# A change to a kernel

A Trainium2 kernel in Tile. Each change is traced through the code before it is run; then its result is given, and at the end why.

## The inputs

From the reference program:

~~~python
kernel_name = 'mk_decoder_postln_d1_seqx_r4_1c490b'
~~~

The reference program's inputs, by name, type and shape:

~~~text
x: float32 [16, 256, 512]
fside_S2_0: float32 [256]
ctx_2048: float32 [16, 256, 512]
L0_attn_w_norm: float32 [512]
L0_attn_W_in: float32 [2576, 512]
L0_attn_w_conv: float32 [1024, 1, 4]
L0_attn_dt_bias: float32 [16]
L0_attn_A_log: float32 [16]
L0_attn_W_h2i: float32 [1024, 16]
L0_attn_W_out: float32 [512, 1024]
L0_xattn_k: float32 [32, 512]
L0_ffn_W: float32 [512, 512]
L0_ffn_b: float32 [512]
L0_ffn_lora_A: float32 [8, 16, 512]
L0_ffn_lora_B: float32 [8, 512, 16]
L0_ffn_gate_w: float32 [8, 512]
L0_ffn_gate_b: float32 [8]
~~~

## The kernel

This version passes the check below.

~~~python
from contextlib import ExitStack
import concourse.bass as bass
import concourse.tile as tile
from concourse import mybir
from concourse.masks import make_identity
from concourse._compat import with_exitstack
F32 = mybir.dt.float32
AF = mybir.ActivationFunctionType
ALU = mybir.AluOpType
AX = mybir.AxisListType
PSUM = bass.MemoryType.PSUM
P = 128
B, S, D = 16, 256, 512
KD = D // P
NTOK = B * S
DI = 1024
NI = DI // P
H1, NST = 16, 16
HT = H1 * NST // P
HH = P // NST
RMS_EPS = 1.1920929e-07
LN_EPS = 1e-05
GT = 512
TT = GT // P
GB = GT // S
NH = 8
HX = S // NH
NL = D // P
NE, R = 8, 16
HP = P // 2
BLOCKS_IN, SWAPPED_IN = (0, 1, 2, 3), (1, 3)
BLOCKS_OUT, SWAPPED_OUT = (1, 0, 3, 2), (2, 3)
PAIRS = ((2, 0), (3, 0), (3, 1), (2, 1), (1, 0), (3, 2))
QUADRANTS = (
    (2, 0, 0), (0, 0, 1), (3, 1, 0), (1, 1, 1),
    (0, 0, 0), (2, 0, 1), (1, 1, 0), (3, 1, 1),
    (3, 0, 0), (1, 0, 1), (2, 1, 0), (0, 1, 1),
)
ER = NE * R
def layer_norm_stats(nc, pool, nhalf, src, tag):
    st = pool.tile([P, 6], F32, tag=f"st_{tag}", name=f"st_{tag}")
    nc.vector.bn_stats(st, src)
    mv = pool.tile([P, 2], F32, tag=f"mv_{tag}", name=f"mv_{tag}")
    nc.vector.bn_aggr(mv, st)
    ve = pool.tile([P, 1], F32, tag=f"ve_{tag}", name=f"ve_{tag}")
    nc.vector.tensor_scalar_add(ve, mv[:, 1:2], LN_EPS)
    rs = pool.tile([P, 1], F32, tag=f"rs_{tag}", name=f"rs_{tag}")
    nc.gpsimd.tensor_tensor(rs, ve, nhalf[:, 0:1], ALU.pow)
    return mv, rs
@with_exitstack
def decoder_kernel(
    ctx: ExitStack,
    tc: tile.TileContext,
    x,
    xT,
    ctxT,
    skip,
    toep,
    w_norm,
    Wxi,
    Wz,
    Wbc,
    WdtT,
    w_conv,
    dt_bias,
    A_log,
    Wh2iT,
    WoutT,
    WffnT,
    b_ffn,
    WglT,
    gate_b,
    loraB,
    out,
):
    nc = tc.nc
    const = ctx.enter_context(tc.tile_pool(name="const", bufs=1))
    ident = const.tile([P, P], F32, name="ident")
    make_identity(nc, ident)
    nhalf = const.tile([P, TT], F32, name="nhalf")
    nc.gpsimd.memset(nhalf, -0.5)
    ctx.enter_context(tc.manual_schedule())
    dram = ctx.enter_context(tc.tile_pool(name="dram", bufs=1, space=bass.MemoryType.DRAM))
    SH = S // P
    first = [dram.tile([B, P, D], F32, name=f"first{i}") for i in range(SH)]
    wp = ctx.enter_context(tc.tile_pool(name="w", bufs=1))
    big = ctx.enter_context(tc.tile_pool(name="big", bufs=2))
    q2 = ctx.enter_context(tc.tile_pool(name="q2", bufs=2))
    q3 = ctx.enter_context(tc.tile_pool(name="q3", bufs=3))
    ps_t = ctx.enter_context(tc.tile_pool(name="ps_t", bufs=2, space=PSUM))
    ps_s = ctx.enter_context(tc.tile_pool(name="ps_s", bufs=2, space=PSUM))
    NQ, BQ = 2, B // 2
    def load_T(h):
        both = big.tile([P, NQ * NL * BQ * NH * NH + 10 * P], F32, tag="big", name="kv")
        kv, T = both[:, 0 : NQ * NL * BQ * NH * NH], both[:, NQ * NL * BQ * NH * NH :]
        T = T.rearrange("p (k l) -> p k l", l=P)
        nc.sync.dma_start(T, toep[h])
        return kv.rearrange("p (q k b j i) -> p q (k b) j i", q=NQ, k=NL, j=NH, i=NH), T
    def load_c(h):
        cT = q3.tile([P, NQ, 6, BQ * NH], F32, tag="cT", name="cT")
        nc.sync.dma_start(cT, ctxT[h])
        return cT
    def load_v(h):
        vn = q3.tile([P, D], F32, tag="vn", name="vn", bufs=1)
        sh, hs = divmod(h, P // NH)
        nc.sync.dma_start(vn, first[sh][:, hs * NH : (hs + 1) * NH, :])
        return vn
    def turned_v(vn):
        tr = ps_t.tile([P, NL, P], F32, tag="tr", name="tr")
        for k, blk in enumerate(BLOCKS_IN):
            nc.tensor.transpose(tr[:, k, :], vn[:, blk * P : (blk + 1) * P], ident)
        vT = q2.tile([P, NQ, NL, BQ * NH], F32, tag="vT", name="vT")
        nc.scalar.copy(
            vT.rearrange("p q k t -> p k q t"), tr.rearrange("p k (q t) -> p k q t", q=NQ)
        )
        return vT
    def products(vT, cT, kv, q):
        full = [P, NL * BQ // 2, NH, NH]
        for k in (0, NL // 2):
            blks = slice(k, k + NL // 2)
            last = nc.vector.tensor_tensor(
                kv[:, q, k * BQ : (k + NL // 2) * BQ],
                vT[:, q, blks].rearrange("p k (b i) -> p (k b) i", i=NH).unsqueeze(2)
                .to_broadcast(full),
                cT[:, q, 1 + k : 1 + k + NL // 2].rearrange("p k (b j) -> p (k b) j", j=NH).unsqueeze(3)
                .to_broadcast(full),
                ALU.mult,
            )
        return last
    with ExitStack() as s1:
        w1 = s1.enter_context(tc.tile_pool(name="w1", bufs=1))
        xp = s1.enter_context(tc.tile_pool(name="x1", bufs=2 * TT))
        p1 = s1.enter_context(tc.tile_pool(name="p1", bufs=1))
        p2 = s1.enter_context(tc.tile_pool(name="p2", bufs=2))
        gp = s1.enter_context(tc.tile_pool(name="gp", bufs=NI))
        ps_mm = s1.enter_context(tc.tile_pool(name="ps_mm", bufs=4, space=PSUM))
        xg = x.rearrange("b (c p) d -> (b c) p d", p=P)
        xTg = xT.rearrange("(k p) n -> p k n", p=P)
        NG = NTOK // GT
        def load_x(g):
            xs = []
            for t in range(TT):
                xt = xp.tile([P, D], F32, tag="xt", name="xt")
                nc.sync.dma_start(xt, xg[g * TT + t])
                xs.append(xt)
            return xs
        xnT = p1.tile([P, KD, GT], F32, name="xnT")
        Xs = {
            "11": xnT[:, 0:2, 0:S],
            "12": xnT[:, 0:2, S:],
            "21": xnT[:, 2:4, 0:S],
            "22": xnT[:, 2:4, S:],
        }
        XT = p1.tile([P, 4, 2, S], F32, name="XT")
        for i in range(4):
            Xs[f"T{i + 1}"] = XT[:, i]
        def load_xT(g, queue):
            queue.dma_start(xnT, xTg[:, :, g * GT : (g + 1) * GT])
        A11, A12, A22, S3, S1, S2, S4 = range(7)
        def token_sums(eng):
            eng.tensor_tensor(Xs["T1"], Xs["12"], Xs["11"], ALU.subtract)
            eng.tensor_tensor(Xs["T2"], Xs["22"], Xs["T1"], ALU.subtract)
            eng.tensor_tensor(Xs["T3"], Xs["22"], Xs["12"], ALU.subtract)
            eng.tensor_tensor(Xs["T4"], Xs["21"], Xs["T2"], ALU.subtract)
        def weight_sums(eng, w, p):
            eng.tensor_tensor(w[:, p, S1], w[:, p, S3], w[:, p, A22], ALU.add)
            eng.tensor_tensor(w[:, p, S2], w[:, p, S1], w[:, p, A11], ALU.subtract)
            eng.tensor_tensor(w[:, p, S3], w[:, p, A11], w[:, p, S3], ALU.subtract)
            eng.tensor_tensor(w[:, p, S4], w[:, p, A12], w[:, p, S2], ALU.subtract)
        xs_next = load_x(0)
        wn = wp.tile([P, KD], F32, name="wn")
        nc.scalar.dma_start(wn, w_norm.rearrange("(k p) -> p k", p=P))
        load_xT(0, nc.scalar)
        w_xi = big.tile([P, NI // 2, 7, 2, P], F32, tag="big", name="w_xi")
        for p in range(NI // 2):
            nc.sync.dma_start(w_xi[:, p, 0:4], Wxi[:, p])
        wc = w1.tile([P, NI, 4], F32, name="wc")
        nc.sync.dma_start(wc, w_conv.rearrange("(c p) o k -> p c (o k)", p=P))
        w_dt = w1.tile([P, KD, 2 * H1], F32, name="w_dt")
        nc.sync.dma_start(w_dt, WdtT.rearrange("(k p) t -> p k t", p=P))
        dtb = w1.tile([P, H1], F32, name="dtb")
        nc.sync.dma_start(dtb, dt_bias.partition_broadcast(P))
        expA = w1.tile([P, H1], F32, name="expA")
        nc.sync.dma_start(expA, A_log.partition_broadcast(P))
        w_z = big.tile([P, NI // 2, 7, 2, P], F32, tag="big", name="w_z")
        for p in range(NI // 2):
            nc.sync.dma_start(w_z[:, p, 0:4], Wz[:, p])
        w_bc = w1.tile([P, 2, 7, 2, P], F32, name="w_bc")
        nc.sync.dma_start(w_bc[:, :, 0:4], Wbc)
        w_h = w1.tile([P, 2, P], F32, name="w_h")
        nc.gpsimd.memset(w_h, 0.0)
        for q in range(4):
            nc.sync.dma_start(
                w_h[32 * q : 32 * q + H1],
                Wh2iT.rearrange("h (cc q i) -> q h cc i", q=4, i=P)[q],
            )
        w_o = w1.tile([P, NI, D], F32, name="w_o")
        nc.sync.dma_start(w_o, WoutT.rearrange("(c p) d -> p c d", p=P))
        xis = [p1.tile([P, GB, S + 3], F32, name=f"xi{i}") for i in range(4)]
        for t in xis:
            nc.gpsimd.memset(t[:, :, 0:3], 0.0)
        mean = w1.tile([P, 2, NST], F32, name="mean")
        nc.gpsimd.memset(mean, 0.0)
        nc.gpsimd.memset(mean[0:64, 0, :], 1.0 / 64)
        nc.gpsimd.memset(mean[64:128, 1, :], 1.0 / 64)
        sel = w1.tile([P, HT, 4, 2 * H1], F32, name="sel")
        nc.gpsimd.memset(sel, 0.0)
        def bank():
            return ps_mm.tile([P, 512], F32, tag="mm", name="mm")
        def product(ps, w, p, a, b, start=False, stop=False, upon=False):
            for kc in range(2):
                nc.tensor.matmul(
                    ps,
                    w[:, p, a, kc, :],
                    Xs[b][:, kc, :],
                    start=start and kc == 0,
                    stop=stop and kc == 1,
                    skip_group_check=upon,
                )
        def first_products(w, p, third):
            al, be = [
                ps_s.tile([P, 512], F32, tag="s", name="s") if third else bank() for _ in range(2)
            ]
            product(al[:, 0:S], w, p, A11, "11", start=True)
            product(al[:, S:], w, p, S2, "T2", stop=True)
            product(be[:, 0:S], w, p, S1, "T1", start=True)
            product(be[:, S:], w, p, S3, "T3", stop=True)
            return al, be
        def first_sums(al, be, to):
            u = p2.tile([P, S], F32, tag="u", name="u", bufs=3)
            nc.scalar.copy(u, al[:, 0:S])
            nc.vector.tensor_tensor(u, u, al[:, S:], ALU.add)
            nc.vector.tensor_tensor(to[3], u, be[:, S:], ALU.add)
            nc.vector.tensor_tensor(to[3], to[3], be[:, 0:S], ALU.add)
            return u
        def last_products(al, be, w, p):
            product(al[:, 0:S], w, p, A12, "21", upon=True)
            product(be[:, 0:S], w, p, S4, "22", upon=True)
            product(be[:, S:], w, p, A22, "T4", upon=True)
        def last_sums(al, be, u, to, func):
            nc.scalar.activation(to[0], al[:, 0:S], func)
            nc.vector.tensor_tensor(to[1], u, be[:, 0:S], ALU.add)
            nc.vector.tensor_tensor(to[2], u, be[:, S:], ALU.add)
        def rms(xs):
            ss = p2.tile([P, TT], F32, tag="ss", name="ss")
            for t in range(TT):
                sq = p2.tile([P, D], F32, tag="acc", name="sq", bufs=6)
                nc.scalar.activation(sq, xs[t], AF.Square, accum_out=ss[:, t : t + 1])
            ms = p2.tile([P, TT], F32, tag="ms", name="ms")
            nc.vector.tensor_scalar(ms, ss, 1.0 / D, RMS_EPS, ALU.mult, ALU.add)
            rstd = p2.tile([P, TT], F32, tag="rstd", name="rstd")
            nc.gpsimd.tensor_tensor(rstd, ms, nhalf, ALU.pow)
            return rstd
        def along_tokens(rstd):
            ps = ps_t.tile([P, GT], F32, tag="tr", name="rt")
            for t in range(TT):
                nc.tensor.matmul(
                    ps[:, t * P : (t + 1) * P],
                    rstd[:, t : t + 1].to_broadcast([P, P]),
                    ident,
                    start=True,
                    stop=True,
                )
            return ps
        def normed(rt):
            for kc in range(KD):
                nc.vector.scalar_tensor_tensor(
                    xnT[:, kc, :], xnT[:, kc, :], wn[:, kc : kc + 1], rt, ALU.mult, ALU.mult
                )
        bcs = [P, TT, H1]
        def dt_heads():
            d32 = ps_t.tile([P, P], F32, tag="tr", name="d32")
            for kc in range(KD):
                for q in range(TT):
                    nc.tensor.matmul(
                        d32[32 * q : 32 * (q + 1), :],
                        w_dt[:, kc, :],
                        xnT[:, kc, q * P : (q + 1) * P],
                        start=(kc == 0),
                        stop=(kc == KD - 1),
                    )
            dsb = p1.tile([P, P], F32, tag="dsb", name="dsb")
            nc.scalar.copy(dsb, d32)
            return dsb
        def widened(src, ht):
            wide = p2.tile([P, TT, HH, NST], F32, tag="wide", name="wide")
            nc.gpsimd.tensor_copy(
                wide,
                src[:, :, ht * HH : (ht + 1) * HH]
                .unsqueeze(3)
                .to_broadcast([P, TT, HH, NST]),
            )
            return wide
        def small(name):
            return p1.tile(bcs, F32, tag=name, name=name)
        def decays(dsb):
            dtok = ps_t.tile([P, TT, 2 * H1], F32, tag="tr", name="dtok")
            nc.tensor.transpose(dtok.rearrange("p t h -> p (t h)"), dsb, ident)
            dt, ab, e = small("dt"), small("ab"), small("e")
            nc.vector.tensor_tensor(
                dt, dtok[:, :, 0:H1], dtb.unsqueeze(1).to_broadcast(bcs), ALU.add
            )
            nc.vector.tensor_scalar(ab, dt, -1.0, None, ALU.mult)
            nc.vector.tensor_tensor(ab, ab, dt, ALU.max)
            nc.scalar.activation(e, ab, AF.Exp, scale=-1.0)
            yield
            u1, lg = small("u1"), small("lg")
            nc.vector.tensor_scalar_add(u1, e, 1.0)
            nc.scalar.activation(lg, u1, AF.Ln)
            yield
            same = small("same")
            nc.vector.tensor_scalar(same, u1, 1.0, None, ALU.is_equal)
            nc.vector.tensor_tensor(lg, lg, same, ALU.add)
            nc.vector.tensor_scalar_add(u1, u1, -1.0)
            nc.vector.tensor_tensor(u1, u1, same, ALU.add)
            nc.vector.reciprocal(u1, u1)
            nc.vector.tensor_tensor(lg, lg, u1, ALU.mult)
            nc.vector.tensor_tensor(lg, lg, e, ALU.mult)
            nc.vector.tensor_scalar(dt, dt, 0.0, None, ALU.max)
            nc.vector.tensor_tensor(dt, dt, lg, ALU.add)
            dA = small("dA")
            nc.vector.tensor_tensor(dA, dt, expA.unsqueeze(1).to_broadcast(bcs), ALU.mult)
            nc.scalar.activation(dA, dA, AF.Exp, scale=-1.0)
            dts[:] = [dt, dA]
            wides[:] = [widened(dt, 0), widened(dA, 0)]
            yield
        dts, wides = [], []
        def spread(wide):
            ps = ps_t.tile([P, GT], F32, tag="tr", name="bc")
            for t in range(TT):
                nc.tensor.transpose(
                    ps[:, t * P : (t + 1) * P],
                    wide[:, t].rearrange("p h n -> p (h n)"),
                    ident,
                )
            return ps
        for ht in range(HT):
            for q in range(4):
                nc.vector.tensor_reduce(
                    sel[:, ht, q, ht * HH : (ht + 1) * HH],
                    ident.rearrange("p (h n) -> p h n", n=NST),
                    AX.X,
                    ALU.add,
                )
        normed(along_tokens(rms(xs_next)))
        weight_sums(nc.gpsimd, w_xi, 0)
        token_sums(nc.vector)
        weight_sums(nc.gpsimd, w_xi, 1)
        nc.scalar.activation(expA, expA, AF.Exp)
        for p in range(NI // 2):
            weight_sums(nc.gpsimd, w_z, p)
        for p in range(2):
            weight_sums(nc.gpsimd, w_bc, p)
        def with_identity(w):
            for k, blk in enumerate(BLOCKS_OUT):
                own = w[:, k, blk * P : (blk + 1) * P]
                if blk in SWAPPED_OUT:
                    for a, b in ((0, HP), (HP, 0)):
                        half = own[:, a : a + HP]
                        nc.vector.tensor_tensor(half, half, ident[:, b : b + HP], ALU.add)
                else:
                    nc.vector.tensor_tensor(own, own, ident, ALU.add)
        def centred(w, cols):
            ps = ps_t.tile([P, 512], F32, tag="tr", name="mw")
            for kc in range(KD):
                nc.tensor.matmul(
                    ps[:, 0:cols], share, w[:, kc, :], start=(kc == 0), stop=(kc == KD - 1)
                )
            for kc in range(KD):
                nc.vector.tensor_tensor(w[:, kc, :], w[:, kc, :], ps[:, 0:cols], ALU.subtract)
        heads = {}
        for g in range(NG):
            xs = xs_next
            more = g + 1 < NG
            if more:
                xs_next = load_x(g + 1)
            else:
                cTs = [load_c(0), load_c(1)]
            accs, zs, silus = [], [], []
            def places(kind, p):
                if kind == "x":
                    two = [t[:, :, 3:] for t in (xis[2 * p % 4], xis[2 * p % 4 + 1])]
                    return [t[:, b, :] for t in two for b in range(GB)]
                if kind == "z":
                    two = [gp.tile([P, GT], F32, tag="zs", name="zs") for _ in range(2)]
                    zs.extend(two)
                else:
                    two = [p2.tile([P, GT], F32, tag=kind, name=kind) for _ in range(2)]
                    (Bs if kind == "b" else Cs).extend(two)
                return [t[:, b * S : (b + 1) * S] for t in two for b in range(GB)]
            Bs, Cs = [], []
            def mixed(c):
                xi = xis[c % 4]
                acc = p2.tile([P, GB, S], F32, tag="acc", name="acc", bufs=6)
                nc.vector.tensor_scalar(acc, xi[:, :, 3:], wc[:, c, 3:4], None, ALU.mult)
                for k in range(2, -1, -1):
                    nc.vector.scalar_tensor_tensor(
                        acc, xi[:, :, k : k + S], wc[:, c, k : k + 1], acc, ALU.mult, ALU.add
                    )
                accs.append(acc)
                silus.append(acc)
            def head_means(ht):
                xm = ps_t.tile([P, GT], F32, tag="tr", name="xm")
                for q in range(4):
                    nc.tensor.matmul(
                        xm[32 * q : 32 * (q + 1), :],
                        mean.rearrange("p h n -> p (h n)"),
                        accs[4 * ht + q].rearrange("p b s -> p (b s)"),
                        start=True,
                        stop=True,
                    )
                m = p2.tile([P, GT], F32, tag="acc", name="m", bufs=6)
                nc.scalar.copy(m, xm)
                return m
            def states(ht, m, dtS, dAS):
                nc.vector.tensor_tensor(m, m, dtS, ALU.mult)
                nc.vector.tensor_tensor(Bs[ht], Bs[ht], m, ALU.mult)
                for b in range(GB):
                    one = Bs[ht][:, b * S : (b + 1) * S]
                    nc.vector.tensor_tensor_scan(
                        one, dAS[:, b * S : (b + 1) * S], one, 0.0, ALU.mult, ALU.add
                    )
            def outputs(ht):
                nc.vector.tensor_tensor(Bs[ht], Bs[ht], Cs[ht], ALU.mult)
            kinds = {"x": w_xi, "z": w_z, "b": w_bc, "c": w_bc}
            order = [("x", 0), ("z", 0), ("x", 1), ("x", 2), ("z", 1), ("x", 3)]
            if g == 0:
                order = [("x", 0), ("x", 1), ("z", 0), ("x", 2), ("z", 1), ("x", 3)]
            order += [("b", 0), ("c", 1), ("z", 2), ("z", 3)]
            before = None
            def finish_products():
                kind, p, al, be, u, to = before
                last_products(al, be, kinds[kind], p)
            def finish_sums():
                kind, p, al, be, u, to = before
                last_sums(al, be, u, to, AF.Silu if kind == "z" else AF.Copy)
                ready, silus[:] = silus[:], []
                for acc in ready:
                    nc.scalar.activation(acc, acc, AF.Silu)
                if kind == "x":
                    mixed(2 * p)
                    mixed(2 * p + 1)
                if kind == "z":
                    nc.scalar.activation(to[1], to[1], AF.Silu)
                    nc.scalar.activation(zs[2 * p + 1], zs[2 * p + 1], AF.Silu)
            for i, (kind, p) in enumerate(order):
                if g == 1 and i == 2:
                    with_identity(w_f)
                if g == 1 and i in (5, 6):
                    centred(*((w_f, D), (w_gl, NE + ER))[i - 5])
                if i == 6:
                    ms = [head_means(0)]
                if i == 7:
                    spreads = [spread(w) for w in wides]
                    wides = [widened(d, 1) for d in dts]
                al, be = first_products(kinds[kind], p, i % 3 == 0)
                if i == 8:
                    ms.append(head_means(1))
                    dtS = spread(wides[0])
                if i == 9:
                    yps = ps_t.tile([P, GT], F32, tag="tr", name="yps")
                    for ht in range(HT):
                        nc.tensor.matmul(
                            yps,
                            sel[:, ht].rearrange("p q h -> p (q h)"),
                            Bs[ht],
                            start=(ht == 0),
                            stop=(ht == HT - 1),
                        )
                if before is not None:
                    finish_products()
                if i == 8:
                    dAS = spread(wides[1])
                to = places(kind, p)
                u = first_sums(al, be, to)
                if i == 9:
                    yT = p2.tile([P, GT], F32, tag="wide", name="yT")
                    nc.scalar.copy(yT, yps)
                if before is not None:
                    finish_sums()
                if i == 7:
                    states(0, ms[0], *spreads)
                if i == 8:
                    outputs(0)
                    states(1, ms[1], dtS, dAS)
                    outputs(1)
                    if more:
                        rstd = rms(xs_next)
                before = (kind, p, al, be, u, to)
                if g == 0 and i < 2:
                    weight_sums(nc.vector, w_xi, 2 + i)
                if g == 0:
                    if i == 1:
                        parts = decays(dt_heads())
                    if 1 <= i <= 3:
                        next(parts)
            def spread_heads(cc):
                pss = []
                for q in range(4):
                    ps = bank()
                    nc.tensor.matmul(
                        ps,
                        w_h[32 * q : 32 * (q + 1), cc, :],
                        yT[32 * q : 32 * (q + 1), :],
                        start=True,
                        stop=True,
                    )
                    pss.append(ps)
                return pss
            def gated(cc, pss):
                for q in range(4):
                    z = zs[4 * cc + q]
                    nc.vector.tensor_tensor(z, z, pss[q], ALU.mult)
            pss = spread_heads(0)
            finish_products()
            gated(0, pss)
            finish_sums()
            gated(1, spread_heads(1))
            if more:
                load_xT(g + 1, nc.sync)
            for n, t in enumerate(range(TT) if more else (0, 2, 1, 3)):
                ps = bank()
                for c in range(NI):
                    nc.tensor.matmul(
                        ps,
                        zs[c][:, t * P : (t + 1) * P],
                        w_o[:, c, :],
                        start=(c == 0),
                        stop=(c == NI - 1),
                    )
                    if not more and n == 3 and c == 3:
                        heads["vT"] = turned_v(heads["vn"].pop(0))
                        heads["vn"] = [load_v(1)]
                if not more and n == 3:
                    for q in range(NQ):
                        products(heads["vT"], cTs[0], kvs[0][0], q)
                if more and n == 1:
                    parts = decays(dt_heads())
                r = xs[t]
                nc.vector.scalar_tensor_tensor(r, r, 2.0, ps, ALU.mult, ALU.add)
                mv, rs = layer_norm_stats(nc, p2, nhalf, r, "a")
                nc.vector.tensor_scalar(r, r, mv[:, 0:1], rs, ALU.subtract, ALU.mult)
                bi, sh = divmod(g * TT + t, SH)
                nc.sync.dma_start(first[sh][bi], r)
                if more and n == 0:
                    normed(along_tokens(rstd))
                    token_sums(nc.gpsimd)
                if more and n > 0:
                    next(parts)
                if not more and n == 1:
                    heads["vn"] = [load_v(0)]
                    kvs = [load_T(0), load_T(1)]
                if g == 0 and n == 0:
                    skip_bc = wp.tile([P, S], F32, name="skip_bc")
                    nc.sync.dma_start(skip_bc, skip.partition_broadcast(P))
                    w_gl = wp.tile([P, KD, NE + ER], F32, name="w_gl")
                    nc.sync.dma_start(w_gl, WglT.rearrange("(k p) e -> p k e", p=P))
                    w_f = wp.tile([P, KD, D], F32, name="w_f")
                    nc.sync.dma_start(w_f, WffnT.rearrange("(k p) o -> p k o", p=P))
                    w_lb = wp.tile([ER, D], F32, name="w_lb")
                    nc.sync.dma_start(w_lb, loraB)
                    b_bc = wp.tile([P, D], F32, name="b_bc")
                    nc.sync.dma_start(b_bc, b_ffn.partition_broadcast(P))
                    gb_bc = wp.tile([P, NE], F32, name="gb_bc")
                    nc.sync.dma_start(gb_bc, gate_b.partition_broadcast(P))
                    tri = wp.tile([P, NE, NE], F32, name="tri")
                    nc.gpsimd.memset(tri, 0.0)
                    for e in range(1, NE):
                        nc.gpsimd.memset(tri[:, e, 0:e], 1.0)
                    share = wp.tile([P, P], F32, name="share")
                    nc.gpsimd.memset(share, 1.0 / D)
    with ExitStack() as s2:
        p2 = s2.enter_context(tc.tile_pool(name="r2", bufs=2, reuse_waits="tile"))
        ps_y = s2.enter_context(
            tc.tile_pool(name="ps_y", bufs=1, space=PSUM, reuse_waits="tile")
        )
        full = [P, NQ * NL * BQ, NH]
        def skip_sums(h, kv):
            sk = p2.tile(full, F32, tag="sk", name="sk")
            own = kv.rearrange("p q k j i -> p (q k) (j i)")[:, :, 0 : NH * NH : NH + 1]
            nc.gpsimd.tensor_tensor(
                sk,
                own,
                skip_bc[:, h * NH : (h + 1) * NH].unsqueeze(1).to_broadcast(full),
                ALU.mult,
            )
            return sk
        def skip_sum(sk):
            ws = p2.tile([P, NQ, NL * BQ], F32, tag="ws", name="ws")
            nc.vector.tensor_reduce(ws.rearrange("p q k -> p (q k)"), sk, AX.X, ALU.add)
            return ws
        def skip_term(cT, ws, behind):
            t = p2.tile([P, NQ, NL * BQ, NH], F32, tag="sk", name="t")
            shape = [P, NQ, NL * BQ, NH]
            ins = nc.gpsimd.tensor_tensor(
                t,
                cT[:, :, 1 : 1 + NL].rearrange("p q k (b j) -> p q (k b) j", j=NH),
                ws.unsqueeze(3).to_broadcast(shape),
                ALU.mult,
            )
            if behind is not None:
                wait_for(ins, behind)
            return t.rearrange("p q (k b) j -> p q k (b j)", k=NL)
        def with_residual(t, vT):
            o = p2.tile([P, NQ, NL, BQ * NH], F32, tag="o", name="o")
            nc.gpsimd.tensor_tensor(o[:, :, 1:3], t[:, :, 0::3], vT[:, :, 0::3], ALU.add)
            for a, b in ((0, HP), (HP, 0)):
                nc.gpsimd.tensor_tensor(
                    o[b : b + HP, :, 0::3],
                    t[a : a + HP, :, 1:3],
                    vT[a : a + HP, :, 1:3],
                    ALU.add,
                )
            return o
        def wait_for(ins, other):
            tc.add_manual_dep(
                ins.ins,
                other.ins.name,
                mybir.DependencyInfo(
                    mybir.DependencyClass.Sync, mybir.DependencyReason.DATA
                ),
                reason="order",
            )
        def new_y():
            return [
                ps_y.tile([P, 2, BQ * NH * NH], F32, tag=f"y{i}", name=f"y{i}") for i in range(2)
            ]
        def bank_of(y, lb):
            n = BLOCKS_OUT.index(lb)
            return y[n // 2][:, n % 2, :]
        def moving(kv, q, mb):
            k = BLOCKS_IN.index(mb)
            return kv[:, q, k * BQ : (k + 1) * BQ].rearrange("p b j i -> p (b j i)")
        def convolve(y, kv, T, q, between=None):
            begun = set()
            def full(n, stop):
                lb, mb = PAIRS[n]
                ins = nc.tensor.matmul(
                    bank_of(y, lb),
                    T[:, n, :],
                    moving(kv, q, mb),
                    start=lb not in begun,
                    stop=stop,
                    skip_group_check=True,
                )
                begun.add(lb)
                return ins
            def quadrant(lb, r, c):
                rows, cols = slice(r * HP, (r + 1) * HP), slice(c * HP, (c + 1) * HP)
                start = lb not in begun and (lb, c) not in begun
                begun.add((lb, c))
                return nc.tensor.matmul(
                    bank_of(y, lb)[cols],
                    T[rows, len(PAIRS) + lb, cols],
                    moving(kv, q, lb)[rows],
                    start=start,
                    stop=False,
                    skip_group_check=True,
                )
            for n in range(len(PAIRS)):
                if n == 3 and between is not None:
                    between()
                full(n, n >= len(PAIRS) - 2)
            begin = [quadrant(*e) for e in QUADRANTS[:4]]
            one = p2.tile([P, 1], F32, tag="one", name="one")
            seen = nc.scalar.copy(one, nhalf[:, 0:1])
            for ins in begin:
                wait_for(seen, ins)
            for e in QUADRANTS[4:8]:
                quadrant(*e)
            for e in QUADRANTS[8:]:
                wait_for(quadrant(*e), seen)
        def contract(y, cT, red, q):
            prs = []
            for i in (1, 0):
                pr = p2.tile([P, P, NH], F32, tag="pr", name="pr")
                nc.vector.tensor_tensor(
                    pr.rearrange("p (k b j) i -> p k b j i", k=2, j=NH),
                    y[i].rearrange("p k (b j i) -> p k b j i", j=NH, i=NH),
                    cT[:, q, 4 * i : 4 * i + 2].rearrange("p k (b i) -> p k b i", i=NH)
                    .unsqueeze(3).to_broadcast([P, 2, BQ, NH, NH]),
                    ALU.mult,
                )
                prs.append((i, pr))
            for i, pr in prs:
                nc.vector.tensor_reduce(
                    red[:, q, 2 * i : 2 * i + 2, :].rearrange("p k t -> p (k t)"),
                    pr,
                    AX.X,
                    ALU.add,
                )
        def centred_squares(src, total, tag, between=None):
            nm = p2.tile([P, 1], F32, tag=f"nm_{tag}", name=f"nm_{tag}")
            nc.gpsimd.tensor_scalar(nm, total, -1.0 / D, None, ALU.mult)
            if between is not None:
                between()
            sq = p2.tile([P, D], F32, tag="sq", name="sq")
            var = p2.tile([P, 1], F32, tag=f"var_{tag}", name=f"var_{tag}")
            nc.scalar.activation(sq, src, AF.Square, bias=nm, accum_out=var)
            rs = p2.tile([P, 1], F32, tag=f"rs_{tag}", name=f"rs_{tag}")
            nc.gpsimd.tensor_scalar(var, var, 1.0 / D, LN_EPS, ALU.mult, ALU.add)
            nc.gpsimd.tensor_tensor(rs, var, nhalf[:, 0:1], ALU.pow)
            return nm, rs
        def transposed(src):
            tr = ps_t.tile([P, KD, P], F32, tag="tr", name="tr")
            for kc in range(KD):
                nc.tensor.transpose(tr[:, kc, :], src[kc], ident)
            return tr
        def gates(gl, rs):
            lg = p2.tile([P, NE], F32, tag="lg", name="lg")
            nc.vector.scalar_tensor_tensor(lg, gl[:, 0:NE], rs, gb_bc, ALU.mult, ALU.add)
            nm = p2.tile([P, 1], F32, tag="nm", name="nm")
            nc.vector.tensor_reduce(nm, lg, AX.X, ALU.max, negate=True)
            ex = p2.tile([P, NE], F32, tag="ex", name="ex")
            nc.scalar.activation(ex, lg, AF.Exp, bias=nm)
            sq = [P, NE, NE]
            own = lg.unsqueeze(2).to_broadcast(sq)
            other = lg.unsqueeze(1).to_broadcast(sq)
            cmp = p2.tile([P, NE, 2, NE], F32, tag="cmp", name="cmp")
            nc.vector.tensor_tensor(cmp[:, :, 1, :], other, own, ALU.is_equal)
            nc.vector.tensor_tensor(cmp[:, :, 0, :], other, own, ALU.is_gt)
            nc.vector.tensor_tensor(cmp[:, :, 1, :], cmp[:, :, 1, :], tri, ALU.mult)
            rank = p2.tile([P, NE], F32, tag="rank", name="rank")
            nc.vector.tensor_reduce(rank, cmp, AX.XY, ALU.add)
            den = p2.tile([P, 1], F32, tag="den", name="den")
            nc.vector.scalar_tensor_tensor(
                ex, rank, 1.5, ex, ALU.is_lt, ALU.mult, accum_out=den
            )
            nc.vector.reciprocal(den, den)
            xa = p2.tile([P, NE, R], F32, tag="xa", name="xa")
            nc.vector.scalar_tensor_tensor(
                xa,
                gl[:, NE:].rearrange("p (e r) -> p e r", r=R),
                den,
                ex.unsqueeze(2).to_broadcast([P, NE, R]),
                ALU.mult,
                ALU.mult,
            )
            return xa
        def finish(h, base, rs):
            x3 = p2.tile([P, D], F32, tag="x3", name="x3")
            total = p2.tile([P, 1], F32, tag="sum_c", name="sum_c")
            nc.vector.scalar_tensor_tensor(
                x3, base, rs, b_bc, ALU.mult, ALU.add, accum_out=total
            )
            nm, rs = centred_squares(x3, total, "c")
            nb = p2.tile([P, 1], F32, tag="nb", name="nb")
            nc.gpsimd.tensor_tensor(nb, nm, rs, ALU.mult)
            return h, x3, nb, rs
        def store(h, x3, nb, rs):
            res = p2.tile([P, D], F32, tag="res", name="res")
            nc.scalar.activation(res, x3, AF.Identity, bias=nb, scale=rs)
            nc.sync.dma_start(out[h * P : (h + 1) * P, :], res)
        vT_next, vns = heads["vT"], heads["vn"]
        sk_next = skip_sums(0, kvs[0][0])
        vT_after = turned_v(vns.pop(0))
        vns.append(load_v(2))
        cTs.append(load_c(2))
        def centre(o_l, between):
            tr = transposed([o_l[:, lc, :] for lc in range(NL)])
            src = tr.rearrange("p c l -> p (c l)")
            sq = p2.tile([P, D], F32, tag="sq", name="sq")
            total = p2.tile([P, 1], F32, tag="sum_b", name="sum_b")
            nc.scalar.activation(sq, src, AF.Identity, accum_out=total)
            return centred_squares(src, total, "b", between)[1]
        last, done = None, None
        for h in range(HX + 1):
            on, nxt, ff = h < HX, h + 1 < HX, last is not None
            if ff:
                o_f, red_f, y_f, cT_f = last
                contract(y_f, cT_f, red_f, 1)
                o_l = p2.tile([P, NL, P], F32, tag="ol", name="ol")
                nc.vector.tensor_tensor(
                    o_l.rearrange("p k (q t) -> p k q t", q=NQ),
                    o_f.rearrange("p q k t -> p k q t"),
                    red_f.rearrange("p q k t -> p k q t"),
                    ALU.add,
                )
            ready = finish(*done) if done is not None else None
            if on:
                (kv, T), cT, vT = kvs.pop(0), cTs.pop(0), vT_next
                red = p2.tile([P, NQ, NL, BQ * NH], F32, tag="red", name="red")
                y = new_y()
                convolve(y, kv, T, 0)
                ws = skip_sum(sk_next)
            behind = None
            if nxt:
                kv_n, cT_n, vT_next = kvs[0][0], cTs[0], vT_after
                behind = products(vT_next, cT_n, kv_n, 0)
            skips = []
            def skip():
                if on:
                    skips.append(skip_term(cT, ws, behind))
            if on:
                contract(y, cT, red, 0)
            if ff:
                rs = centre(o_l, skip)
            else:
                skip()
            if on:
                o = with_residual(skips[0], vT)
            if ff:
                gl = ps_s.tile([P, NE + ER], F32, tag="s", name="gl")
                for kc in range(KD):
                    nc.tensor.matmul(
                        gl, o_l[:, kc, :], w_gl[:, kc, :], start=(kc == 0), stop=(kc == KD - 1)
                    )
                base = ps_s.tile([P, D], F32, tag="s", name="base")
                for kc in range(KD):
                    nc.tensor.matmul(
                        base, o_l[:, kc, :], w_f[:, kc, :], start=(kc == 0), stop=False
                    )
                xa = gates(gl, rs)
            if ready is not None:
                store(*ready)
            if nxt:
                products(vT_next, cT_n, kv_n, 1)
                sk_next = skip_sums(h + 1, kv_n)
            turned = []
            def turn():
                if ff:
                    xat = ps_s.tile([ER, P], F32, tag="s", name="xat")
                    nc.tensor.transpose(xat, xa.rearrange("p e r -> p (e r)"), ident)
                    xaT = p2.tile([ER, P], F32, tag="xaT", name="xaT")
                    nc.scalar.copy(xaT, xat)
                    turned.append(xaT)
            if on:
                y = new_y()
                convolve(y, kv, T, 1, turn)
            else:
                turn()
            if ff:
                nc.tensor.matmul(base, turned[0], w_lb, start=False, stop=True)
                done = (h - 1, base, rs)
            if h + 2 < HX:
                vT_after = turned_v(vns.pop(0))
                kvs.append(load_T(h + 2))
                if h + 3 < HX:
                    vns.append(load_v(h + 3))
                    cTs.append(load_c(h + 3))
            last = (o, red, y, cT) if on else None
        store(*finish(*done))
def kernel(**inputs):
    import numpy as np
    import concourse.bacc as bacc
    from concourse.bass_utils import run_bass_kernel_spmd
    a = {n: np.asarray(v) for n, v in inputs.items()}
    k = a["L0_xattn_k"]
    def places(blk, swapped):
        return blk * P + (np.arange(P) + (HP if blk in swapped else 0)) % P
    kpad = np.zeros((HX, P + D), k.dtype)
    kpad[:, P:] = k
    lags = np.stack(
        [
            places(lb, SWAPPED_OUT)[None, :] - places(mb, SWAPPED_IN)[:, None]
            for lb, mb in PAIRS + tuple((i, i) for i in range(NL))
        ],
        axis=1,
    )
    toep = kpad[:, np.where(lags < 0, 0, lags + P)]
    order_in = np.concatenate([places(i, SWAPPED_IN) for i in range(NL)])
    rows_out = np.concatenate([places(i, SWAPPED_OUT) for i in BLOCKS_OUT])
    ctx = a["ctx_2048"].reshape(2, B // 2, HX, NH, D)
    blocks = [places(i, SWAPPED_IN) for i in BLOCKS_IN]
    blocks = [places(1, SWAPPED_OUT)] + blocks + [places(2, SWAPPED_OUT)]
    ctxT = np.stack([ctx[..., i] for i in blocks]).transpose(3, 5, 1, 0, 2, 4)
    W_in = a["L0_attn_W_in"]
    def pairs(w):
        w = w.reshape(-1, 2, P, 2, 2, P).transpose(5, 0, 1, 3, 4, 2)
        return np.stack([w[:, :, 0, 0], w[:, :, 0, 1], w[:, :, 1, 1], w[:, :, 1, 0]], axis=2)
    lora_A = a["L0_ffn_lora_A"].reshape(ER, D)
    given = {
        "x": a["x"][..., order_in],
        "xT": a["x"].reshape(NTOK, D).T,
        "ctxT": ctxT.reshape(HX, P, 2, 6, B // 2 * NH),
        "skip": a["fside_S2_0"],
        "toep": toep,
        "w_norm": a["L0_attn_w_norm"],
        "Wxi": pairs(W_in[DI : 2 * DI]),
        "Wz": pairs(W_in[0:DI]),
        "Wbc": pairs(W_in[2 * DI + H1 :]),
        "WdtT": W_in[2 * DI : 2 * DI + 2 * H1].T,
        "w_conv": a["L0_attn_w_conv"],
        "dt_bias": a["L0_attn_dt_bias"],
        "A_log": a["L0_attn_A_log"],
        "Wh2iT": a["L0_attn_W_h2i"].T,
        "WoutT": a["L0_attn_W_out"].T[:, order_in],
        "WffnT": a["L0_ffn_W"].T[rows_out],
        "b_ffn": a["L0_ffn_b"],
        "WglT": np.concatenate([a["L0_ffn_gate_w"], lora_A], axis=0).T[rows_out],
        "gate_b": a["L0_ffn_gate_b"],
        "loraB": a["L0_ffn_lora_B"].transpose(0, 2, 1).reshape(ER, D),
    }
    nc = bacc.Bacc("TRN2", target_bir_lowering=False, num_devices=1)
    arrays, args = {}, []
    for name, v in given.items():
        v = np.ascontiguousarray(v)
        arrays[f"in_{name}"] = v
        args.append(
            nc.dram_tensor(f"in_{name}", v.shape, mybir.dt.from_np(v.dtype), kind="ExternalInput").ap()
        )
    args.append(nc.dram_tensor("out_0", (NTOK, D), F32, kind="ExternalOutput").ap())
    with tile.TileContext(nc) as tc:
        decoder_kernel(tc, *args)
    r = run_bass_kernel_spmd(nc, [arrays], core_ids=[0])
    got = r.results[0]["out_0"].reshape(HX, B, NH, D)
    return np.ascontiguousarray(got.transpose(1, 0, 2, 3)).reshape(B, S, D)
~~~

## The check

Each version is built for the chip and then run in the instruction-level simulator with its race detector on. The run must end, and the outputs must be finite and agree with the reference within bounds. A version can fail by a data race, a semaphore race, a deadlock, NaN or inf, wrong values, a read of memory that it has not written, or a refusal by the build. The simulator fills memory that was never written with NaN and refuses most reads of bytes that still belong to an earlier tile. Tile gives a tile its slot at its first write; tiles of one tag take their slots in the order in which the code first writes them, while other ready work may be reordered; a deadlock over slots is found when the kernel is built.

## Change 1, to the kernel above

~~~diff
--- before.py
+++ after.py
@@ -670,25 +670,24 @@
                 quadrant(*e)
             for e in QUADRANTS[8:]:
                 wait_for(quadrant(*e), seen)
+        def multiplied(y, cT, q, i):
+            pr = p2.tile([P, P, NH], F32, tag="pr", name="pr")
+            nc.vector.tensor_tensor(
+                pr.rearrange("p (k b j) i -> p k b j i", k=2, j=NH),
+                y[i].rearrange("p k (b j i) -> p k b j i", j=NH, i=NH),
+                cT[:, q, 4 * i : 4 * i + 2].rearrange("p k (b i) -> p k b i", i=NH)
+                .unsqueeze(3).to_broadcast([P, 2, BQ, NH, NH]),
+                ALU.mult,
+            )
+            return pr
+        def reduced(pr, red, q, i):
+            nc.vector.tensor_reduce(
+                red[:, q, 2 * i : 2 * i + 2, :].rearrange("p k t -> p (k t)"), pr, AX.X, ALU.add
+            )
         def contract(y, cT, red, q):
-            prs = []
-            for i in (1, 0):
-                pr = p2.tile([P, P, NH], F32, tag="pr", name="pr")
-                nc.vector.tensor_tensor(
-                    pr.rearrange("p (k b j) i -> p k b j i", k=2, j=NH),
-                    y[i].rearrange("p k (b j i) -> p k b j i", j=NH, i=NH),
-                    cT[:, q, 4 * i : 4 * i + 2].rearrange("p k (b i) -> p k b i", i=NH)
-                    .unsqueeze(3).to_broadcast([P, 2, BQ, NH, NH]),
-                    ALU.mult,
-                )
-                prs.append((i, pr))
-            for i, pr in prs:
-                nc.vector.tensor_reduce(
-                    red[:, q, 2 * i : 2 * i + 2, :].rearrange("p k t -> p (k t)"),
-                    pr,
-                    AX.X,
-                    ALU.add,
-                )
+            prs = [multiplied(y, cT, q, i) for i in (1, 0)]
+            for i, pr in zip((1, 0), prs):
+                reduced(pr, red, q, i)
         def centred_squares(src, total, tag, between=None):
             nm = p2.tile([P, 1], F32, tag=f"nm_{tag}", name=f"nm_{tag}")
             nc.gpsimd.tensor_scalar(nm, total, -1.0 / D, None, ALU.mult)
@@ -763,9 +762,15 @@
             total = p2.tile([P, 1], F32, tag="sum_b", name="sum_b")
             nc.scalar.activation(sq, src, AF.Identity, accum_out=total)
             return centred_squares(src, total, "b", between)[1]
+        def turned_gates(xa):
+            xat = ps_s.tile([ER, P], F32, tag="s", name="xat")
+            nc.tensor.transpose(xat, xa.rearrange("p e r -> p (e r)"), ident)
+            xaT = p2.tile([ER, P], F32, tag="xaT", name="xaT")
+            nc.scalar.copy(xaT, xat)
+            return xaT
         last, done = None, None
-        for h in range(HX + 1):
-            on, nxt, ff = h < HX, h + 1 < HX, last is not None
+        for h in range(HX):
+            nxt, ff = h + 1 < HX, last is not None
             if ff:
                 o_f, red_f, y_f, cT_f = last
                 contract(y_f, cT_f, red_f, 1)
@@ -777,28 +782,24 @@
                     ALU.add,
                 )
             ready = finish(*done) if done is not None else None
-            if on:
-                (kv, T), cT, vT = kvs.pop(0), cTs.pop(0), vT_next
-                red = p2.tile([P, NQ, NL, BQ * NH], F32, tag="red", name="red")
-                y = new_y()
-                convolve(y, kv, T, 0)
-                ws = skip_sum(sk_next)
+            (kv, T), cT, vT = kvs.pop(0), cTs.pop(0), vT_next
+            red = p2.tile([P, NQ, NL, BQ * NH], F32, tag="red", name="red")
+            y = new_y()
+            convolve(y, kv, T, 0)
+            ws = skip_sum(sk_next)
             behind = None
             if nxt:
                 kv_n, cT_n, vT_next = kvs[0][0], cTs[0], vT_after
                 behind = products(vT_next, cT_n, kv_n, 0)
             skips = []
             def skip():
-                if on:
-                    skips.append(skip_term(cT, ws, behind))
-            if on:
-                contract(y, cT, red, 0)
+                skips.append(skip_term(cT, ws, behind))
+            contract(y, cT, red, 0)
             if ff:
                 rs = centre(o_l, skip)
             else:
                 skip()
-            if on:
-                o = with_residual(skips[0], vT)
+            o = with_residual(skips[0], vT)
             if ff:
                 gl = ps_s.tile([P, NE + ER], F32, tag="s", name="gl")
                 for kc in range(KD):
@@ -819,16 +820,9 @@
             turned = []
             def turn():
                 if ff:
-                    xat = ps_s.tile([ER, P], F32, tag="s", name="xat")
-                    nc.tensor.transpose(xat, xa.rearrange("p e r -> p (e r)"), ident)
-                    xaT = p2.tile([ER, P], F32, tag="xaT", name="xaT")
-                    nc.scalar.copy(xaT, xat)
-                    turned.append(xaT)
-            if on:
-                y = new_y()
-                convolve(y, kv, T, 1, turn)
-            else:
-                turn()
+                    turned.append(turned_gates(xa))
+            y = new_y()
+            convolve(y, kv, T, 1, turn)
             if ff:
                 nc.tensor.matmul(base, turned[0], w_lb, start=False, stop=True)
                 done = (h - 1, base, rs)
@@ -838,8 +832,47 @@
                 if h + 3 < HX:
                     vns.append(load_v(h + 3))
                     cTs.append(load_c(h + 3))
-            last = (o, red, y, cT) if on else None
-        store(*finish(*done))
+            last = (o, red, y, cT)
+        o_f, red_f, y_f, cT_f = last
+        o_l = p2.tile([P, NL, P], F32, tag="ol", name="ol")
+        o_l = o_l.rearrange("p k (q t) -> p k q t", q=NQ)
+        def sum_of(q, ks):
+            nc.vector.tensor_tensor(
+                o_l[:, ks, q, :], o_f[:, q, ks, :], red_f[:, q, ks, :], ALU.add
+            )
+        sum_of(0, slice(0, NL))
+        tr = ps_t.tile([P, KD, P], F32, tag="tr", name="tr")
+        gl = ps_s.tile([P, NE + ER], F32, tag="s", name="gl")
+        base = ps_s.tile([P, D], F32, tag="s", name="base")
+        for i in (1, 0):
+            pr = multiplied(y_f, cT_f, 1, i)
+            if i:
+                ready = finish(*done)
+            reduced(pr, red_f, 1, i)
+            ks = slice(2 * i, 2 * i + 2)
+            sum_of(1, ks)
+            own = [(kc, o_l[:, kc].rearrange("p q t -> p (q t)")) for kc in (2 * i, 2 * i + 1)]
+            for kc, src in own:
+                nc.tensor.transpose(tr[:, kc, :], src, ident)
+            for ps, w in ((gl, w_gl), (base, w_f)):
+                for kc, src in own:
+                    nc.tensor.matmul(
+                        ps,
+                        src,
+                        w[:, kc, :],
+                        start=(kc == 2),
+                        stop=(ps is gl and kc == 1),
+                        skip_group_check=True,
+                    )
+        _, rs = layer_norm_stats(nc, p2, nhalf, tr.rearrange("p c l -> p (c l)"), "b")
+        xaT = turned_gates(gates(gl, rs))
+        store(*ready)
+        nc.tensor.matmul(base, xaT, w_lb, start=False, stop=True, skip_group_check=True)
+        x3 = p2.tile([P, D], F32, tag="x3", name="x3")
+        nc.vector.scalar_tensor_tensor(x3, base, rs, b_bc, ALU.mult, ALU.add)
+        mv, rs = layer_norm_stats(nc, p2, nhalf, x3, "c")
+        nc.vector.tensor_scalar(x3, x3, mv[:, 0:1], rs, ALU.subtract, ALU.mult)
+        nc.sync.dma_start(out[(HX - 1) * P : HX * P, :], x3)
 def kernel(**inputs):
     import numpy as np
     import concourse.bacc as bacc
~~~

### Trace

1. The diff in order.
   - `contract` is split into `multiplied` (tag `pr`, reads `y[i]` and `cT`) and `reduced` (writes `red[:, q, 2i:2i+2]`).
   - `turned_gates` is lifted out of `turn` (tag `s` in `ps_s`, tag `xaT`).
   - The loop becomes `range(HX)` and the `on` tests go.
   - A tail is added for head 31 (HX = 256/8 = 32). It uses `ol`, `tr`, `gl`, `base`, two `pr` tiles, `finish(*done)`, `layer_norm_stats` tags `b` and `c`, `gates`, `store`, a new `x3` and one output DMA.

2. Refactored `contract`. The list comprehension emits multiplies for i = 1, 0. The zip then emits reductions for 1, 0 with their own `pr`. Order, slices and slots (two `pr`) equal the old body, so the instruction stream is unchanged.

3. Loop trips.
   - h=0: `last` is None, so ff is false, `skip()` runs directly, and `turn` does nothing.
   - h=15: every `on` branch was true before; the sequence is identical.
   - h=31: nxt is false and `behind` is None. `kvs.pop(0)` gets head 31, appended at h=29 by `load_T(h + 2)`. Head 30's gates and base are made, giving `done = (30, base, rs)`. `last` holds head 31.
   - The removed trip h=32 did contract q=1, `finish(done)` for head 30, centre, gates, store of 30 and base of 31. The final line stored 31. The tail must supply each of these.

4. Does the tail cover every part of `o_l`? `sum_of(0, slice(0, 4))` writes q=0 for all k, reading `red_f[:, 0]`, which `contract(y, cT, red, 0)` wrote at h=31. For i=1: `pr` from `y_f[1]`, `reduced` writes `red_f[:, 1, 2:4]`, and `sum_of(1, 2:4)` follows. Only then are kc 2 and 3 read. For i=0: `red_f[:, 1, 0:2]`, `sum_of(1, 0:2)`, kc 0 and 1. `o_l` is viewed as [128, 4, 2, 64], and `o_l[:, kc]` flattens to 128 contiguous columns, all written. No unwritten byte is read. DVE writing k 0:2 while PE reads k 2:4 touches disjoint bytes, and each producer-consumer pair is seen in the tile's access history.

5. `ps_s` slots, bufs=2. At h=31: gl takes one, base the other, and xat takes gl's after `gates`. In the tail, gl's first write needs xat's slot, free after the `nc.scalar.copy(xaT, xat)`. Could tail `base` wait for the old base for ever? Its first write is the matmul for kc=2 inside trip i=1. `if i: ready = finish(*done)` stands earlier in that trip and is the last reader of the old base. So the release precedes the need. The tail's xat is third: gl is last read in `gates`, whose instructions are issued before the transpose. `base` keeps its slot. No cycle.

6. PSUM flags. Matmuls go gl kc2 (start), kc3, base kc2 (start), kc3, then gl kc0, kc1 (stop), base kc0, kc1, then `w_lb` with start=False, stop=True. Does any other start clear base's bits? The Trainium skill's PSUM page says a `first_mm` clears only the bank containing its output, over the quadrants written. gl, base, tr and xat each own a bank while live: `tr` is 4·128·4 = 2048 bytes, base 2048, gl 136·4 padded to a bank. Transposes into `tr` never add to one another. The order 2, 3, 0, 1 sums the same four terms, and `start=(kc == 2)` falls on the first issued. The groups are closed before `gates` and before `x3` read them.

7. PSUM banks and collisions. `ps_t` 2, `ps_s` 2, and `ps_y` two tags of two banks make 8, unchanged. While DVE reads `y_f[0]`, PE writes tr, gl and base in other banks. `bn_stats` on `tr` follows all four transposes by dependency. No unordered bank pair remains.

8. Arithmetic of the new statistics. The old route was the mean from an accumulated sum, a centred square, ×1/D + eps, pow -0.5. The new route is `bn_stats` over 512 columns, `bn_aggr`, variance + LN_EPS, pow -0.5. `tr` has tokens on partitions and all 512 channels on the free axis, so the variance is the same per-token quantity; channel order does not matter. The first stage's use for its layer norm fixes column 1 as the variance. A PSUM source is one tensor input for VectorE, which the PSUM page allows. The means of gl and base need no correction, since `centred` already took them out of `w_f` and `w_gl`.

9. Final expression. `x3 = base * rs + b_bc` is the same as `finish`. Then (x3 − mean)·rs through `tensor_scalar` with subtract, mult replaces x3·rs + nb, where nb = −mean·rs; equal to rounding. Rows `31*P:32*P` are written once, and `store(*ready)` writes rows of head 30. Both are present.

10. Reused tags. `rs_b` has the same [P,1] shape in both users. Head 30's `rs` is read in `finish` before the tail's `rs_b` is written. `ready` holds one `rs_c`, `nb` and `x3`; `store` is emitted before the new `x3` and `rs_c`, and two slots exist anyway. `rs` is rebound in the tail only after `done` already captured its value. The two `pr` tiles each have a reduction before any further reuse.

11. Space. The new tags are st, mv and ve for b and c: a few hundred bytes. Stage two holds about 90 KB outside and about 42 KB in `r2`, far below 208 KiB.

12. Name scope. `o_l` is rebound before `sum_of` is called; `ps is gl` compares the same object; `tr`, `w`, `own` in other helpers are their own parameters or locals. GpSimd work is only `pow` on SBUF [P,1] operands, so PSUM is not touched by it.

13. The riskiest access is tail `base` taking the slot of head 30's base, closed by `if i: ready = finish(*done)` ahead of the first matmul. Next is the permuted accumulation, closed by `start=(kc == 2)` and private banks. Nothing found fails; the forecast is that the version passes, with leftover risk in a check on interleaved groups.

Verdict before the run: it passes the check (chance of passing: 91 in 100).

### Result

The version passed the check. It also gave the right result on a Trainium2 chip.

## Why change 1 passed

A near version deadlocked:

~~~text
DeadlockException: Deadlock detected!
Tile base_9369 (needed by I-9378, InstMatmult from kernel.py::857) is waiting for a slot of tag 's' of pool 'ps_s' (bufs=2); all of that tag's slots are held by base_9313, gl_9368.
If the tiles on a line above must be live at the same time, raise bufs= for their tag or give some of them another tag.
  line 935, in kernel: with tile.TileContext(nc) as tc:
~~~

From that version to this one:

~~~diff
--- before.py
+++ after.py
@@ -847,4 +847,6 @@
         for i in (1, 0):
             pr = multiplied(y_f, cT_f, 1, i)
+            if i:
+                ready = finish(*done)
             reduced(pr, red_f, 1, i)
             ks = slice(2 * i, 2 * i + 2)
@@ -864,5 +866,4 @@
                     )
         _, rs = layer_norm_stats(nc, p2, nhalf, tr.rearrange("p c l -> p (c l)"), "b")
-        ready = finish(*done)
         xaT = turned_gates(gates(gl, rs))
         store(*ready)
~~~

The tightest place is tag `s` of `ps_s`, which has two slots. When the tail begins, one slot holds head 30's `base`, kept alive by `done`. The tail's `gl` takes the other slot. The tail's `base` is first written by its kc = 2 matmul in trip i = 1, so it needs the old base's slot then. The last reader of the old base is the `scalar_tensor_tensor` inside `finish`. In this version `if i: ready = finish(*done)` stands before `reduced` and before those matmuls, so the slot is released first.

The near version called `ready = finish(*done)` only after the loop and `layer_norm_stats`. The message says that `base_9369`, needed by a matmul, waits while `base_9313` and `gl_9368` hold both slots. By the code, `base_9313` is head 30's tile. The slot would be released only by the `scalar_tensor_tensor` of `finish`, which `tc.manual_schedule()` keeps behind `bn_stats` on VectorE; `bn_stats` waits for the kc 0 and 1 transposes into `tr`, and those stand behind the waiting matmul on TensorE. That differing line is the whole fault, and it was found at build time, so no program reached a chip.

The rule comes from the message and the stated slot behaviour: the last reader of a held tile must not itself wait, through its data or through a fixed order on an engine, for the first write that needs its slot. The accumulation also holds: `start=(kc == 2)` falls on the first matmul issued in each bank, as the PSUM page requires.

The trace in hindsight. Step 5 decided it: it counted the two slots and closed the risk with the same line that separates this version from the deadlocked one. Step 12 is false in "GpSimd work is only `pow`": `finish(*done)` in the tail also issues `nc.gpsimd.tensor_scalar` twice and `nc.gpsimd.tensor_tensor(nb, nm, rs, ALU.mult)`. All three use SBUF operands, so its conclusion about PSUM stands. The result settles step 13's doubt about a check on the interleaved groups, and the chip run gave the right result with the new statistics and the kc order 2, 3, 0, 1. No step rested on left-out lines.

To carry over. When a peeled last iteration writes a new tile in a full PSUM tag while the previous head's tile is still held, list the slot holders at that first write and check that the held tile's last reader is issued before it.
